# A change to a kernel

A Trainium2 kernel in Tile. Each change is traced through the code before it is run; then its result is given, and at the end why.

## The kernel

This version passes the check below.

~~~python
from contextlib import ExitStack
import concourse.bass as bass
import concourse.tile as tile
from concourse import mybir
from concourse.bass import ts
from concourse.masks import make_identity
from concourse._compat import with_exitstack
F32 = mybir.dt.float32
BF16 = mybir.dt.bfloat16
F16 = mybir.dt.float16
I32 = mybir.dt.int32
AF = mybir.ActivationFunctionType
ALU = mybir.AluOpType
AX = mybir.AxisListType
PSUM = bass.MemoryType.PSUM
DRAM = bass.MemoryType.DRAM
SP = mybir.EngineType.SP
LN_EPS = 1e-5
DEN_EPS = 1e-8
FLT_MAX = 3.4028234663852886e38
@with_exitstack
def rwkv_moe_block(
    ctx: ExitStack,
    tc: tile.TileContext,
    x: bass.AP,
    time_decay: bass.AP,
    time_mix_k: bass.AP,
    time_mix_v: bass.AP,
    time_mix_r: bass.AP,
    wkT: bass.AP,
    wvT: bass.AP,
    wrT: bass.AP,
    woT: bass.AP,
    ln_g: bass.AP,
    ln_b: bass.AP,
    w1: bass.AP,
    b1: bass.AP,
    w2: bass.AP,
    b2: bass.AP,
    w_router: bass.AP,
    b_router: bass.AP,
    out: bass.AP,
):
    nc = tc.nc
    P = 128
    B, T, C = x.shape
    E, _, H = w1.shape
    K = 2
    NC = C // P
    NH = H // P
    TB = 512
    NS = TB // P
    NTOK = B * T
    NB = NTOK // TB
    BPS = T // TB
    NT = NTOK // P
    NU = K * NT + E - 1
    NSING = E + 1
    NPAIR = (NU - NSING) // 2
    assert 2 * NPAIR + NSING == NU
    NW = NPAIR + NSING
    KMAX = (NU + 1) // 2
    NFULL = -((E * (2 * P - 1) - K * NTOK) // (2 * P))
    ROW = C + 2 * E
    HEAD = 4
    HT = NT // 2
    x_rows = x.rearrange("b t d -> (b t) d")
    x_t = x.rearrange("b (n p) d -> p (b n) d", p=P)
    out_rows = out.rearrange("b t d -> (b t) d")
    const = ctx.enter_context(tc.tile_pool(name="const", bufs=1))
    dram = ctx.enter_context(tc.tile_pool(name="dram", bufs=1, space=DRAM))
    small = ctx.enter_context(tc.tile_pool(name="small", bufs=2))
    kvr_pool = ctx.enter_context(tc.tile_pool(name="kvr", bufs=HEAD))
    mixes = ctx.enter_context(tc.tile_pool(name="mixes", bufs=2))
    ps_h = ctx.enter_context(tc.tile_pool(name="ps_h", bufs=2, space=PSUM))
    ps_y = ctx.enter_context(tc.tile_pool(name="ps_y", bufs=2, space=PSUM))
    ps_a = ctx.enter_context(tc.tile_pool(name="ps_a", bufs=2, space=PSUM))
    ps_t = ctx.enter_context(tc.tile_pool(name="ps_t", bufs=2, space=PSUM))
    table = dram.tile([NTOK, ROW], F32, name="table")
    acc = dram.tile([NTOK + 2 * P, C], F32, name="acc")
    table_t = table.rearrange("(n p) r -> p n r", p=P)
    acc_t = acc[0:NTOK, :].rearrange("(n p) d -> p n d", p=P)
    routing = ctx.enter_context(ExitStack())
    rout = routing.enter_context(tc.tile_pool(name="rout", bufs=1))
    xpool = routing.enter_context(tc.tile_pool(name="xpool", bufs=1))
    hmix = routing.enter_context(tc.tile_pool(name="hmix", bufs=5))
    fronts = routing.enter_context(ExitStack())
    rpool = fronts.enter_context(tc.tile_pool(name="rpool", bufs=2, side="right"))
    xts = []
    def load_x(b):
        t = rpool.tile([P, NS, C], F32, tag="x", bufs=4, name=f"x_{b}")
        nc.sync.dma_start(t, x_t[:, ts(b, NS), :])
        xts.append(t)
    load_x(0)
    NV = 6
    n_rows = E * NH + NV * NC
    rows = rpool.tile([n_rows, P], F32, bufs=1, name="rows")
    vectors = (
        time_decay,
        time_mix_k.rearrange("a b c -> (a b c)"),
        time_mix_v.rearrange("a b c -> (a b c)"),
        time_mix_r.rearrange("a b c -> (a b c)"),
        ln_g,
        ln_b,
    )
    nc.sync.dma_start(rows[0 : E * NH, :], b1.rearrange("e (c p) -> (e c) p", p=P))
    for i, v in enumerate(vectors):
        r0 = E * NH + i * NC
        nc.sync.dma_start(rows[r0 : r0 + NC, :], v.rearrange("(c p) -> c p", p=P))
    wr_sb = const.tile([P, NC, E], F32, name="wr_sb")
    nc.sync.dma_start(wr_sb, w_router.rearrange("(c p) e -> p c e", p=P))
    br_bc = const.tile([P, E], F32, name="br_bc")
    nc.sync.dma_start(br_bc, b_router.rearrange("(a e) -> a e", a=1).to_broadcast([P, E]))
    load_x(1)
    load_x(2)
    load_x(3)
    ident = const.tile([P, P], F32, name="ident")
    make_identity(nc, ident)
    upper = const.tile([P, P], BF16, name="upper")
    nc.gpsimd.memset(upper, 1.0)
    nc.gpsimd.affine_select(
        out=upper, in_=upper, compare_op=ALU.is_gt, fill=0.0, base=0,
        pattern=[[1, P]], channel_multiplier=-1,
    )
    power = const.tile([P, 2, 2 * NS], F32, name="power")
    nc.vector.memset(power[:, 0, :], -0.5)
    nc.vector.memset(power[:, 1, :], 0.5)
    prio = rout.tile([P, HT, E], F32, name="prio")
    for e in range(E):
        nc.vector.memset(prio[:, :, e : e + 1], float(E - e))
    ones = const.tile([P, P], BF16, name="ones")
    nc.vector.memset(ones, 1.0)
    restart = rout.tile([P, E, NT], F32, name="restart")
    nc.vector.memset(restart, 1.0)
    nc.vector.memset(restart[:, :, 0:1], 0.0)
    restart3 = rout.tile([P, 3, E], F32, name="restart3")
    nc.vector.memset(restart3, 1.0)
    nc.vector.memset(restart3[:, :, 0:1], 0.0)
    def count(nm, n, dtype=F32, base=0, step=1, chan=0, pool=rout):
        t = pool.tile([P, n], dtype, name=nm)
        nc.gpsimd.iota(
            t, [[step, n]], base=base, channel_multiplier=chan,
            allow_small_or_imprecise_dtypes=True,
        )
        return t
    lo_iota = count("lo_iota", P, F16)
    hi_iota = count("hi_iota", NU, F16)
    e_iota = count("e_iota", E)
    k_iota = count("k_iota", KMAX)
    s_iota = count("s_iota", NSING, base=NSING - 1, step=-1)
    u_iota = count("u_iota", NSING, base=2 * NPAIR)
    token = count("token", NT, F16, base=-NTOK // 2, step=P, chan=1)
    rest_row = rout.tile([P, NU], F32, name="rest_row")
    nc.gpsimd.iota(
        rest_row[:, 0 : NU - 1].rearrange("p (a b) -> p a b", b=2), [[0, NU // 2], [P, 2]],
        base=NTOK, channel_multiplier=1, allow_small_or_imprecise_dtypes=True,
    )
    nc.gpsimd.iota(
        rest_row[:, NU - 1 : NU], [[0, 1]], base=NTOK, channel_multiplier=1,
        allow_small_or_imprecise_dtypes=True,
    )
    less = rout.tile([P, NU], F32, name="less")
    nc.gpsimd.tensor_scalar(less, rest_row, float(-NTOK // 2), 0.0, ALU.add, ALU.add)
    zero = rout.tile([P, C], F32, name="zero")
    nc.gpsimd.memset(zero, 0.0)
    sd2 = const.tile([P, NT], F32, name="sd2")
    sps = [ps_y.tile([P, HT, E], F32, tag="py", name=f"sp{h}") for h in range(2)]
    kvr = [None] * NB
    rrs, mrrs, xaTs = [None] * NB, [None] * NB, [None] * NB
    def stats(blocks):
        n = len(blocks) * NS
        b0 = blocks[0]
        def mk(nm, shape):
            return small.tile(shape, F32, tag=f"{nm}{n}", name=f"{nm}_{b0}")
        st = mk("st", [P, n, 6])
        mv = mk("mv", [P, n, 2])
        for i in range(n):
            nc.vector.bn_stats(st[:, i, :], xts[b0 + i // NS][:, i % NS, :])
            nc.vector.bn_aggr(mv[:, i, :], st[:, i, :])
        mean, var = mv[:, :, 0], mv[:, :, 1]
        g = nc.gpsimd
        rs = mk("rs", [P, n])
        ve = mk("ve", [P, n])
        g.tensor_scalar(ve, var, LN_EPS, 0.0, ALU.add, ALU.add)
        g.tensor_tensor(rs, ve, power[:, 0, 0:n], ALU.pow)
        v2 = mk("v2", [P, n])
        g.tensor_tensor(v2, var, rs, ALU.mult)
        g.tensor_tensor(v2, v2, rs, ALU.mult)
        rr = mk("rr", [P, n])
        g.tensor_scalar(v2, v2, LN_EPS, 0.0, ALU.add, ALU.add)
        g.tensor_tensor(rr, v2, power[:, 0, 0:n], ALU.pow)
        g.tensor_tensor(rr, rr, rs, ALU.mult)
        mrr = mk("mrr", [P, n])
        g.tensor_tensor(mrr, mean, rr, ALU.mult)
        g.tensor_scalar(mrr, mrr, -1.0, 0.0, ALU.mult, ALU.add)
        s2 = sd2[:, b0 * NS : b0 * NS + n]
        g.tensor_tensor(s2, v2, power[:, 1, 0:n], ALU.pow)
        for i, b in enumerate(blocks):
            rrs[b], mrrs[b] = rr[:, ts(i, NS)], mrr[:, ts(i, NS)]
    x2s = [None] * NB
    def normed(b):
        xt = xts[b]
        x2 = x2s[b] = rpool.tile([P, NS, C], F32, tag="x2", name=f"x2_{b}")
        for t in range(NS):
            r, m = rrs[b][:, t : t + 1], mrrs[b][:, t : t + 1]
            if t % 2:
                nc.gpsimd.tensor_scalar(x2[:, t, :], xt[:, t, :], r, m, ALU.mult, ALU.add)
            else:
                nc.scalar.activation(x2[:, t, :], xt[:, t, :], AF.Identity, bias=m, scale=r)
        nc.sync.dma_start(table_t[:, ts(b, NS), 0:C], x2)
    x2Ts = [None] * NB
    def turned(b):
        x2 = x2s[b]
        x2T = x2Ts[b] = rpool.tile([P, NC, TB], F32, tag="x2T", name=f"x2T_{b}")
        home = xpool if b < HEAD else const
        xaT = xaTs[b] = home.tile([P, NC, TB + 1], F32, name=f"xaT_{b}")
        if b % BPS == 0:
            nc.gpsimd.memset(xaT[:, :, 0:1], 0.0)
        else:
            nc.gpsimd.tensor_copy(xaT[:, :, 0:1], xaTs[b - 1][:, :, TB : TB + 1])
        for c in range(NC):
            tp = ps_t.tile([P, TB], F32, tag="pt", name=f"tp_{b}_{c}")
            for t in range(NS):
                nc.tensor.transpose(tp[:, ts(t, P)], x2[:, t, ts(c, P)], ident)
            nc.scalar.copy(x2T[:, c, :], tp)
            nc.scalar.activation(
                xaT[:, c, 1 : TB + 1], tp, AF.Identity, bias=vec(5, c), scale=vec(4, c)
            )
    def routed(b):
        for t in range(NS):
            i = b * NS + t
            for c in range(NC):
                nc.tensor.matmul(
                    sps[i // HT][:, i % HT, :], x2Ts[b][:, c, ts(t, P)], wr_sb[:, c, :],
                    start=(c == 0), stop=(c == NC - 1),
                )
    head_mixes = []
    def blend(b):
        now, last = xaTs[b][:, :, 1 : TB + 1], xaTs[b][:, :, 0:TB]
        dx = mixes.tile([P, NC, TB], F32, tag="dx", bufs=1, name=f"dx_{b}")
        nc.gpsimd.tensor_tensor(dx, now, last, ALU.subtract)
        ms = []
        for i in range(3):
            pool = hmix if b < HEAD and len(head_mixes) % 7 < 5 else mixes
            head_mixes.append(0)
            m = pool.tile([P, NC, TB], F32, tag="mix", name=f"mix{i}_{b}")
            for c in range(NC):
                nc.vector.scalar_tensor_tensor(
                    m[:, c, :], dx[:, c, :], vec(1 + i, c), last[:, c, :], ALU.mult, ALU.add
                )
            ms.append(m)
            yield ms
        return
    def project(b, ms, i, o):
        if kvr[b] is None:
            kvr[b] = kvr_pool.tile([P, 3, NC, TB], F32, tag="kvr", name=f"kvr_{b}")
        w, f, sign = ((wk_sb, AF.Exp, 1.0), (wv_sb, AF.Copy, 1.0), (wrr_sb, AF.Exp, -1.0))[i]
        p = ps_a.tile([P, TB], F32, tag="pa", name=f"p{i}_{b}_{o}")
        for c in range(NC):
            nc.tensor.matmul(
                p, w[:, c, ts(o, P)], ms[i][:, c, :], start=(c == 0), stop=(c == NC - 1)
            )
        nc.scalar.activation(kvr[b][:, i, o, :], p, f, scale=sign)
    def rt(nm, shape=(P, NT, E), dtype=F32, tag=None):
        return rout.tile(list(shape), dtype, tag=tag or nm, name=nm)
    score, rest, cand = rt("score"), rt("rest"), rt("cand", (P, HT, E))
    hot1, hot2 = rt("hot1"), rt("hot2")
    m1, m2, top = rt("m1", (P, NT)), rt("m2", (P, NT)), rt("top", (P, HT))
    hot = rt("hot", (P, E, NT), BF16)
    def bt(ap, n=NT):
        return ap.unsqueeze(2).to_broadcast([P, n, E])
    def be(ap):
        return ap.unsqueeze(2).to_broadcast([P, E, NT])
    def first_best(s, m, h):
        nc.vector.tensor_reduce(m, s, AX.X, ALU.max)
        nc.vector.tensor_tensor(cand, s, bt(m, HT), ALU.is_equal)
        nc.vector.tensor_tensor(cand, cand, prio, ALU.mult)
        nc.vector.tensor_reduce(top, cand, AX.X, ALU.max)
        nc.vector.tensor_tensor(h, cand, bt(top, HT), ALU.is_equal)
    def best_two(half):
        t = slice(half * HT, (half + 1) * HT)
        s = score[:, t, :]
        nc.vector.tensor_tensor(s, sps[half], bt(sd2[:, t], HT), ALU.mult)
        nc.vector.tensor_tensor(
            s, s, br_bc.unsqueeze(1).to_broadcast([P, HT, E]), ALU.add
        )
        nc.vector.tensor_scalar_max(s, s, 0.0)
        first_best(s, m1[:, t], hot1[:, t, :])
        flat = "p t e -> p (t e)"
        nc.vector.scalar_tensor_tensor(
            rest[:, t, :].rearrange(flat), hot1[:, t, :].rearrange(flat), -FLT_MAX,
            s.rearrange(flat), ALU.mult, ALU.add,
        )
        first_best(rest[:, t, :], m2[:, t], hot2[:, t, :])
        nc.vector.tensor_tensor(
            hot[:, :, t].rearrange("p e t -> p t e"), hot1[:, t, :], hot2[:, t, :], ALU.add
        )
    order = ctx.enter_context(tc.manual_schedule())
    stats([0])
    colp = ps_t.tile([P, n_rows], F32, tag="pt", name="colp")
    nc.tensor.transpose(colp, rows, ident[:n_rows, :n_rows])
    cols = const.tile([P, n_rows], F32, name="cols")
    nc.vector.tensor_copy(cols, colp)
    b1cols = dram.tile([E, P, NH], F32, name="b1cols")
    def vec(i, c):
        j = E * NH + i * NC + c
        return cols[:, j : j + 1]
    normed(0)
    stats([1])
    nc.sync.dma_start(
        b1cols.rearrange("e p h -> p e h"),
        cols[:, 0 : E * NH].rearrange("p (e h) -> p e h", e=E),
    )
    attn_w = []
    for nm, src in (("wk", wkT), ("wv", wvT), ("wr", wrT), ("wo", woT)):
        t = const.tile([P, NC, C], F32, name=nm)
        nc.sync.dma_start(t, src.rearrange("(c p) o -> p c o", p=P))
        attn_w.append(t)
    wk_sb, wv_sb, wrr_sb, wo_sb = attn_w
    turned(0)
    normed(1)
    stats([2, 3])
    load_x(4)
    load_x(5)
    turned(1)
    routed(0)
    td = const.tile([P, NC], F32, name="td")
    nc.scalar.activation(td, cols[:, E * NH : E * NH + NC], AF.Exp)
    blends = [None] * NB
    normed(2)
    turned(2)
    routed(1)
    normed(3)
    stats([4, 5])
    for blends[0] in blend(0):
        pass
    load_x(6)
    load_x(7)
    turned(3)
    routed(2)
    normed(4)
    turned(4)
    routed(3)
    normed(5)
    stats([6, 7])
    best_two(0)
    turned(5)
    routed(4)
    normed(6)
    turned(6)
    routed(5)
    normed(7)
    for blends[1] in blend(1):
        pass
    turned(7)
    routed(6)
    routed(7)
    nc.sync.dma_start(acc[0:NTOK, :], x_rows)
    for i in range(2):
        nc.sync.dma_start(acc[NTOK + i * P : NTOK + (i + 1) * P, :], zero)
    fronts.close()
    gpool = ctx.enter_context(tc.tile_pool(name="gpool", bufs=3, side="right"))
    wpool = ctx.enter_context(tc.tile_pool(name="wpool", bufs=2, side="right"))
    def filler():
        for b in range(HEAD):
            if blends[b] is None:
                gen = blend(b)
            for i in range(3):
                if blends[b] is None or len(blends[b]) <= i:
                    blends[b] = next(gen)
                for o in range(NC):
                    project(b, blends[b], i, o)
                    yield
    fill = filler()
    def some(n):
        for _ in range(n):
            next(fill, None)
    some(4)
    best_two(1)
    pre = ps_t.tile([P, 2, E * NT], F32, tag="pt", name="pre")
    hot_flat = hot.rearrange("p e t -> p (e t)")
    nc.tensor.matmul(pre[:, 0, :], upper, hot_flat, start=True, stop=True)
    nc.tensor.matmul(pre[:, 1, :], ones, hot_flat, start=True, stop=True)
    diff = rt("diff", (P, NT))
    nc.gpsimd.tensor_tensor(diff, m2, m1, ALU.subtract)
    e2 = rt("e2", (P, NT))
    nc.scalar.activation(e2, diff, AF.Exp)
    tot = rt("tot", (P, NT))
    nc.gpsimd.tensor_scalar(tot, e2, 1.0, 0.0, ALU.add, ALU.add)
    some(3)
    cum = rt("cum", (P, E, NT))
    cum_flat = cum.rearrange("p e t -> p (e t)")
    nc.vector.tensor_tensor_scan(
        cum_flat, restart.rearrange("p e t -> p (e t)"), pre[:, 1, :], 0.0, ALU.mult, ALU.add
    )
    ni = rt("ni", (P, 3, E), I32)
    nc.vector.tensor_copy(ni[:, 0, :], cum[:, :, NT - 1])
    rank = rt("rank", (P, E, NT))
    rank_flat = rank.rearrange("p e t -> p (e t)")
    nc.vector.tensor_tensor(rank_flat, cum_flat, pre[:, 1, :], ALU.subtract)
    nc.vector.tensor_scalar(ni[:, 1, :], ni[:, 0, :], 8, None, ALU.logical_shift_right)
    nc.vector.tensor_scalar(ni[:, 2, :], ni[:, 0, :], 2 * P - 1, None, ALU.bitwise_and)
    nc.vector.tensor_tensor(rank_flat, rank_flat, pre[:, 0, :], ALU.add)
    fhs = rt("fhs", (P, 3, E))
    rem = rt("rem", (P, E))
    nc.vector.tensor_copy(fhs[:, 0, :], ni[:, 1, :])
    nc.vector.tensor_copy(rem, ni[:, 2, :])
    g1 = rt("g1", (P, NT))
    nc.vector.reciprocal(g1, tot)
    nc.vector.tensor_scalar(fhs[:, 1, :], rem, float(P + 1), None, ALU.is_ge)
    nc.vector.scalar_tensor_tensor(
        fhs[:, 2, :], rem, 1.0, fhs[:, 1, :], ALU.is_ge, ALU.subtract
    )
    fcum = rt("fcum", (P, 3, E))
    nc.vector.tensor_tensor_scan(
        fcum.rearrange("p a e -> p (a e)"), restart3.rearrange("p a e -> p (a e)"),
        fhs.rearrange("p a e -> p (a e)"), 0.0, ALU.mult, ALU.add,
    )
    fbef = rt("fbef", (P, 3, E))
    nc.vector.tensor_tensor(fbef, fcum, fhs, ALU.subtract)
    full = fcum[:, 0, E - 1 : E]
    base_h = rt("base_h", (P, E))
    nc.vector.tensor_scalar(base_h, fbef[:, 1, :], full, float(2 * P), ALU.add, ALU.mult)
    base_s = rt("base_s", (P, E))
    nc.vector.tensor_scalar(
        base_s, fbef[:, 2, :], float(-P), float(P * (NU - 1)), ALU.mult, ALU.add
    )
    base_f = rt("base_f", (P, E))
    nc.vector.tensor_scalar(base_f, fbef[:, 0, :], float(2 * P), None, ALU.mult)
    thr = rt("thr", (P, E))
    nc.vector.tensor_scalar(thr, fhs[:, 0, :], float(2 * P), None, ALU.mult)
    nc.vector.tensor_tensor(base_h, base_h, base_s, ALU.subtract)
    nc.vector.tensor_tensor(base_h, base_h, fhs[:, 1, :], ALU.mult)
    nc.vector.tensor_tensor(base_h, base_h, base_s, ALU.add)
    delta = rt("delta", (P, E))
    nc.vector.scalar_tensor_tensor(
        delta, fcum[:, 0, :], float(-2 * P), base_h, ALU.mult, ALU.add
    )
    pos = rt("pos", (P, E, NT))
    nc.vector.tensor_tensor(pos, rank, be(thr), ALU.is_ge)
    nc.vector.tensor_tensor(pos, pos, be(delta), ALU.mult)
    nc.vector.tensor_tensor(pos, pos, rank, ALU.add)
    nc.vector.tensor_tensor(pos, pos, be(base_f), ALU.add)
    some(5)
    g2 = rt("g2", (P, NT))
    nc.gpsimd.tensor_tensor(g2, e2, g1, ALU.mult)
    r1, r2 = rt("r1", tag="cum"), rt("r2", tag="rank")
    nc.gpsimd.tensor_tensor(r1, hot1, bt(g1), ALU.mult)
    nc.gpsimd.tensor_tensor(r2, hot2, bt(g2), ALU.mult)
    rw = rt("rw", (P, NT, 2 * E))
    nc.gpsimd.tensor_tensor(rw[:, :, 0:E], r2, r1, ALU.add)
    nc.gpsimd.tensor_copy(rw[:, :, E : 2 * E], bt(sd2))
    nc.sync.dma_start(table_t[:, :, C:ROW], rw)
    posk = rt("posk", (P, K, NT))
    for k, h in enumerate((hot1, hot2)):
        at = rt(f"at{k}", tag=("score", "rest")[k])
        nc.vector.tensor_tensor(at, pos.rearrange("p e t -> p t e"), h, ALU.mult)
        nc.vector.tensor_reduce(posk[:, k, :], at, AX.X, ALU.add)
    posi = rt("posi", (P, K * NT), I32)
    nc.vector.tensor_copy(posi, posk.rearrange("p k t -> p (k t)"))
    half = rt("half", (P, 2, K * NT), I32)
    nc.vector.tensor_scalar(half[:, 0, :], posi, P - 1, None, ALU.bitwise_and)
    nc.vector.tensor_scalar(half[:, 1, :], posi, 7, None, ALU.logical_shift_right)
    lohi = rt("lohi", (P, 2, K * NT), F16)
    nc.vector.tensor_copy(lohi, half)
    lo, hi = lohi[:, 0, :], lohi[:, 1, :]
    whose_i = const.tile([P, NW], I32, name="whose_i")
    mine = const.tile([P, NW, E], F32, name="mine")
    def holds(nm, places, limits):
        n, k = places.shape[1], limits.shape[1]
        c = rt(f"{nm}_c", (P, n, k))
        nc.vector.tensor_tensor(
            c, places.unsqueeze(2).to_broadcast([P, n, k]),
            limits.unsqueeze(1).to_broadcast([P, n, k]), ALU.is_ge,
        )
        r = rt(f"{nm}_r", (P, n))
        nc.vector.tensor_reduce(r, c, AX.X, ALU.add)
        return r
    def experts_of_places():
        limits = rt("limits", (P, 2, E))
        nc.vector.tensor_copy(limits[:, 0, :], fcum[:, 0, :])
        nc.vector.tensor_scalar(limits[:, 1, :], fcum[:, 1, :], full, None, ALU.add)
        by_pair = holds("by_pair", k_iota, limits.rearrange("p a e -> p (a e)"))
        by_single = holds("by_single", s_iota, fcum[:, 2, :])
        after = rt("after", (P, KMAX))
        nc.vector.tensor_scalar(after, k_iota, full, float(-E), ALU.is_ge, ALU.mult)
        nc.vector.tensor_tensor(by_pair, by_pair, after, ALU.add)
        whose = rt("whose", (P, NW))
        nc.vector.tensor_copy(whose[:, 0:NPAIR], by_pair[:, 0:NPAIR])
        split = rt("split", (P, NSING))
        used = rt("used", (P, 1))
        nc.vector.tensor_scalar(used, limits[:, 1, E - 1 : E], 2.0, None, ALU.mult)
        nc.vector.tensor_scalar(split, u_iota, used, None, ALU.is_lt)
        n = KMAX - NPAIR
        part = rt("part", (P, 2 * n))
        nc.vector.tensor_copy(
            part.rearrange("p (a b) -> p a b", b=2),
            by_pair[:, NPAIR:KMAX].unsqueeze(2).to_broadcast([P, n, 2]),
        )
        part = part[:, 0:NSING]
        nc.vector.tensor_tensor(part, part, by_single, ALU.subtract)
        nc.vector.tensor_tensor(part, part, split, ALU.mult)
        nc.vector.tensor_tensor(whose[:, NPAIR:NW], part, by_single, ALU.add)
        nc.vector.tensor_scalar_min(whose, whose, float(E - 1))
        nc.vector.tensor_copy(whose_i, whose)
        nc.vector.tensor_tensor(
            mine, whose.unsqueeze(2).to_broadcast([P, NW, E]),
            e_iota.unsqueeze(1).to_broadcast([P, NW, E]), ALU.is_equal,
        )
    inv = ps_y.tile([P, 2 * NU], F32, tag="py", name="inv")
    opool = routing.enter_context(tc.tile_pool(name="opool", bufs=2))
    CH = 8
    for i0 in range(0, K * NT, CH):
        a = opool.tile([P, CH, P], F16, tag="oh_a", name=f"oh_a_{i0}")
        nc.vector.tensor_tensor(
            a, lo_iota.unsqueeze(1).to_broadcast([P, CH, P]),
            lo[:, i0 : i0 + CH].unsqueeze(2).to_broadcast([P, CH, P]), ALU.is_equal,
        )
        bq = opool.tile([P, 2, CH, NU], F16, tag="oh_b", name=f"oh_b_{i0}")
        nc.vector.tensor_tensor(
            bq[:, 0], hi_iota.unsqueeze(1).to_broadcast([P, CH, NU]),
            hi[:, i0 : i0 + CH].unsqueeze(2).to_broadcast([P, CH, NU]), ALU.is_equal,
        )
        nc.gpsimd.tensor_tensor(
            bq[:, 1], bq[:, 0],
            token[:, i0 % NT : i0 % NT + CH].unsqueeze(2).to_broadcast([P, CH, NU]), ALU.mult,
        )
        if i0 == 2 * CH:
            experts_of_places()
        some(1)
        for i in range(CH):
            nc.tensor.matmul(
                inv.rearrange("p (a u) -> p a u", a=2), a[:, i, :], bq[:, :, i, :],
                start=(i0 + i == 0), stop=(i0 + i == K * NT - 1),
            )
    invs = rt("invs", (P, 2, NU))
    nc.vector.tensor_copy(invs, inv.rearrange("p (a u) -> p a u", a=2))
    empty = rt("empty", (P, NU))
    nc.vector.tensor_tensor(empty, invs[:, 0, :], less, ALU.mult)
    row = rt("row", (P, NU))
    nc.vector.tensor_tensor(row, invs[:, 1, :], empty, ALU.subtract)
    into = const.tile([P, NU], I32, name="into")
    nc.vector.tensor_tensor(into, row, rest_row, ALU.add)
    frm = const.tile([P, NU], I32, name="frm")
    nc.vector.tensor_scalar_min(frm, into, float(NTOK - 1))
    some(8)
    routing.close()
    a1 = ctx.enter_context(tc.tile_pool(name="a1", bufs=1))
    a2 = ctx.enter_context(tc.tile_pool(name="a2", bufs=2))
    hpool = ctx.enter_context(tc.tile_pool(name="hpool", bufs=2 * NH))
    before = {}
    def scans(b, o):
        first = b % BPS == 0
        ek, v = kvr[b][:, 0, o, :], kvr[b][:, 1, o, :]
        decay = td[:, o : o + 1].to_broadcast([P, TB])
        d = a2.tile([P, TB], F32, tag=f"den{o}", name=f"den_{b}_{o}")
        n = a2.tile([P, TB], F32, tag=f"num{o}", name=f"num_{b}_{o}")
        last = [0.0 if first else t[:, TB - 1 : TB] for t in before.get(o, (None, None))]
        nc.vector.tensor_tensor_scan(d, decay, ek, 0.0 if first else last[0], ALU.mult, ALU.add)
        kv = a1.tile([P, TB], F32, tag="kv", name=f"kv_{b}_{o}")
        nc.vector.tensor_tensor(kv, ek, v, ALU.mult)
        nc.vector.tensor_tensor_scan(n, decay, kv, 0.0 if first else last[1], ALU.mult, ALU.add)
        before[o] = (d, n)
    zs = {}
    def gated(b, o):
        if o == 0:
            zs[b] = a1.tile([P, NC, TB], F32, tag="z", name=f"z_{b}")
        d, n = before[o]
        er = kvr[b][:, 2, o, :]
        dn = a1.tile([P, TB], F32, tag="dn", name=f"dn_{b}_{o}")
        nc.vector.tensor_scalar(dn, d, DEN_EPS, None, ALU.add)
        nc.vector.scalar_tensor_tensor(dn, er, 1.0, dn, ALU.add, ALU.mult)
        nc.vector.reciprocal(dn, dn)
        nc.vector.tensor_tensor(zs[b][:, o, :], n, dn, ALU.mult)
    def attended(b):
        z = zs[b]
        o_sb = a1.tile([P, NS, C], F32, tag="o_sb", name=f"o_sb_{b}")
        for t in range(NS):
            op = ps_a.tile([P, C], F32, tag="pa", name=f"op_{b}_{t}")
            for c in range(NC):
                nc.tensor.matmul(
                    op, z[:, c, ts(t, P)], wo_sb[:, c, :], start=(c == 0), stop=(c == NC - 1)
                )
            nc.scalar.copy(o_sb[:, t, :], op)
        return o_sb
    seq = []
    for i in range(NSING):
        seq += [NPAIR - 1 - i, NPAIR + i]
    SW = len(seq)
    seq += list(range(NPAIR - NSING - 1, -1, -1))
    assert len(seq) == NW and seq[SW] < NFULL
    def units(w):
        return [2 * w, 2 * w + 1] if w < NPAIR else [NPAIR + w]
    weights, rows_of, xTs, gates = {}, {}, {}, {}
    def load_weights(s):
        if s >= NW:
            return
        w = seq[s]
        ev = nc.values_load(
            whose_i[0:1, w : w + 1], engines=[SP], min_val=0, max_val=E - 1,
            skip_runtime_bounds_check_because="held to the experts by a minimum above",
        )
        b1_sb = wpool.tile([P, NH], F32, tag="b1", name=f"b1_{s}")
        nc.sync.dma_start(b1_sb, b1cols[bass.ds(ev, 1)].rearrange("a p h -> p (a h)"))
        w1_sb = wpool.tile([P, NC, H], F32, tag="w1", name=f"w1_{s}")
        nc.sync.dma_start(w1_sb, w1[bass.ds(ev, 1)].rearrange("a (c p) h -> p (a c) h", p=P))
        b2_sb = wpool.tile([P, C], F32, tag="b2", name=f"b2_{s}")
        nc.sync.dma_start(b2_sb, b2[bass.ds(ev, 1), :].to_broadcast([P, C]))
        w2_sb = wpool.tile([P, NH, C], F32, tag="w2", name=f"w2_{s}")
        nc.sync.dma_start(w2_sb, w2[bass.ds(ev, 1)].rearrange("a (c p) d -> p (a c) d", p=P))
        weights[s] = (w1_sb, b1_sb, w2_sb, b2_sb)
    def gather(s):
        if s >= NW:
            return
        rows_of[s] = []
        for i, u in enumerate(units(seq[s])):
            g = gpool.tile([P, ROW], F32, tag=f"xg{i}", name=f"xg_{s}_{i}")
            nc.gpsimd.indirect_dma_start(
                out=g, out_offset=None, in_=table,
                in_offset=bass.IndirectOffsetOnAxis(ap=frm[:, u : u + 1], axis=0),
                bounds_check=NTOK - 1,
            )
            rows_of[s].append(g)
    def unnorm(s):
        if s >= NW:
            return
        gates[s] = []
        for i, g in enumerate(rows_of[s]):
            nc.vector.tensor_scalar(
                g[:, 0:C], g[:, 0:C], g[:, C + E : C + E + 1], None, ALU.mult
            )
        for i, g in enumerate(rows_of[s]):
            gm = small.tile([P, E], F32, tag=f"gm{i}", name=f"gm_{s}_{i}")
            nc.vector.tensor_tensor(gm, g[:, C : C + E], mine[:, seq[s], :], ALU.mult)
            gate = small.tile([P, 1], F32, tag=f"gate{i}", bufs=3, name=f"gate_{s}_{i}")
            nc.vector.tensor_reduce(gate, gm, AX.X, ALU.add)
            gates[s].append(gate)
    def turn(s):
        if s >= NW:
            return
        n = len(rows_of[s]) * P
        xp = ps_t.tile([P, NC, n], F32, tag="pt", name=f"xp_{s}")
        for i, g in enumerate(rows_of[s]):
            for c in range(NC):
                nc.tensor.transpose(xp[:, c, ts(i, P)], g[:, ts(c, P)], ident)
        xT = xTs[s] = gpool.tile([P, NC, n], F32, tag="xT", bufs=2, name=f"xT_{s}")
        nc.vector.tensor_copy(xT, xp)
    def first_product(s):
        w1_sb, b1_sb = weights[s][0:2]
        xT = xTs[s]
        n = xT.shape[2]
        hs = []
        for j in range(NH):
            hp = ps_h.tile([P, n], F32, tag="ph", name=f"hp_{s}_{j}")
            for c in range(NC):
                nc.tensor.matmul(
                    hp, w1_sb[:, c, ts(j, P)], xT[:, c, :], start=(c == 0), stop=(c == NC - 1)
                )
            h = hpool.tile([P, 2 * P], F32, tag="h", name=f"h_{s}_{j}")
            nc.scalar.activation(h[:, 0:n], hp, AF.Relu, bias=b1_sb[:, j : j + 1])
            hs.append(h)
        return hs
    def second_product(s, hs, i):
        w2_sb, b2_sb = weights[s][2:4]
        u = units(seq[s])[i]
        yp = ps_y.tile([P, C], F32, tag="py", name=f"yp_{s}_{i}")
        for j in range(NH):
            nc.tensor.matmul(
                yp, hs[j][:, ts(i, P)], w2_sb[:, j, :], start=(j == 0), stop=(j == NH - 1)
            )
        y = gpool.tile([P, C], F32, tag="y", bufs=5, name=f"y_{s}_{i}")
        nc.vector.tensor_tensor(y, yp, b2_sb, ALU.add)
        nc.vector.tensor_scalar(y, y, gates[s][i], None, ALU.mult)
        to, last = (acc, NTOK + 2 * P - 1) if s < SW else (out_rows, NTOK - 1)
        return nc.gpsimd.indirect_dma_start(
            out=to, out_offset=bass.IndirectOffsetOnAxis(ap=into[:, u : u + 1], axis=0),
            in_=y, in_offset=None, bounds_check=last, compute_op=ALU.add,
        )
    load_weights(0)
    gather(0)
    gather(1)
    unnorm(0)
    turn(0)
    for s in range(NW):
        load_weights(s + 1)
        gather(s + 2)
        unnorm(s + 1)
        hs = first_product(s)
        b, o = divmod(s, NC)
        if b < NB:
            scans(b, o)
        turn(s + 1)
        if b < NB:
            gated(b, o)
        nxt = HEAD + (s - 3) // 2
        if s % 2 == 1 and HEAD <= nxt < NB:
            for i, ms in enumerate(blend(nxt)):
                for oo in range(NC):
                    project(nxt, ms, i, oo)
        n = len(units(seq[s]))
        adds = [second_product(s, hs, i) for i in range(n)]
        if n == 2:
            tc.declare_no_dep(
                adds[1].ins, adds[0].ins.name,
                reason="a pair's two units hold different tokens",
            )
        if b < NB and o == NC - 1:
            o_sb = attended(b)
            nc.gpsimd.dma_start(acc_t[:, ts(b, NS), :], o_sb, accum_op=ALU.add)
        if s == SW - 1:
            nc.sync.dma_start(out_rows, acc[0:NTOK, :])
_P = "L0_attn_"
_F = "L0_ffn_"
_INS = [
    _P + "x", _P + "time_decay", _P + "time_mix_k", _P + "time_mix_v", _P + "time_mix_r",
    _P + "Wk", _P + "Wv", _P + "Wr", _P + "Wo", _P + "ln_g", _P + "ln_b",
    _F + "W1", _F + "b1", _F + "W2", _F + "b2", _F + "Wr", _F + "br",
]
_TRANSPOSED = {_P + "Wk", _P + "Wv", _P + "Wr", _P + "Wo"}
def kernel(**inputs):
    import numpy as _np
    import concourse.bacc as _bacc
    import concourse.tile as _tile
    from concourse import mybir as _mybir
    from concourse.bass_utils import run_bass_kernel_spmd as _run
    nc = _bacc.Bacc("TRN2", target_bir_lowering=False, num_devices=1)
    arrays, args = {}, []
    for name in _INS:
        a = _np.asarray(inputs[name])
        a = _np.ascontiguousarray(a.T if name in _TRANSPOSED else a)
        arrays[f"in_{name}_dram"] = a
        args.append(
            nc.dram_tensor(
                f"in_{name}_dram", a.shape, _mybir.dt.from_np(a.dtype), kind="ExternalInput"
            ).ap()
        )
    shape = _np.asarray(inputs[_P + "x"]).shape
    o = nc.dram_tensor("out_0_dram", shape, _mybir.dt.float32, kind="ExternalOutput").ap()
    with _tile.TileContext(nc) as tc:
        rwkv_moe_block(tc, *args, o)
    r = _run(nc, [arrays], core_ids=[0])
    return r.results[0]["out_0_dram"]
~~~

## The check

Each version is built for the chip and then run in the instruction-level simulator with its race detector on. The run must end, and the outputs must be finite and agree with the reference within bounds. A version can fail by a data race, a semaphore race, a deadlock, NaN or inf, wrong values, a read of memory that it has not written, or a refusal by the build. The simulator fills memory that was never written with NaN and refuses most reads of bytes that still belong to an earlier tile. Tile gives a tile its slot at its first write; tiles of one tag take their slots in the order in which the code first writes them, while other ready work may be reordered; a deadlock over slots is found when the kernel is built. The race detector takes semaphore waits and drains, with what follows from them, as order. Queue order serves between TensorE's matmuls and transposes, except in the row-tile case below; on another engine it does not order a compute instruction's write after an earlier compute instruction's read, whatever the distance. It also counts as data races, when nothing orders them, two engines on one PSUM bank and 32-partition quadrant, reads included; two matmuls from different row tiles of one tiling mode into one bank and quadrant; and two Pool instructions in which different Q7 cores both read or both write the same 16 partitions, the cores being counted from each operand's start partition. A wait on an engine's compute instruction covers its earlier compute instructions. Most reads of SBUF or PSUM bytes last written under another tensor's name are refused, padding included.

## Change 1, to the kernel above

~~~diff
--- before.py
+++ after.py
@@ -62,7 +62,7 @@
     KMAX = (NU + 1) // 2
     NFULL = -((E * (2 * P - 1) - K * NTOK) // (2 * P))
     ROW = C + 2 * E
-    HEAD = 4
+    HEAD = 3
     HT = NT // 2
     x_rows = x.rearrange("b t d -> (b t) d")
     x_t = x.rearrange("b (n p) d -> p (b n) d", p=P)
@@ -71,7 +71,7 @@
     dram = ctx.enter_context(tc.tile_pool(name="dram", bufs=1, space=DRAM))
     small = ctx.enter_context(tc.tile_pool(name="small", bufs=2))
     kvr_pool = ctx.enter_context(tc.tile_pool(name="kvr", bufs=HEAD))
-    mixes = ctx.enter_context(tc.tile_pool(name="mixes", bufs=2))
+    mixes = ctx.enter_context(tc.tile_pool(name="mixes", bufs=3))
     ps_h = ctx.enter_context(tc.tile_pool(name="ps_h", bufs=2, space=PSUM))
     ps_y = ctx.enter_context(tc.tile_pool(name="ps_y", bufs=2, space=PSUM))
     ps_a = ctx.enter_context(tc.tile_pool(name="ps_a", bufs=2, space=PSUM))
@@ -82,13 +82,12 @@
     acc_t = acc[0:NTOK, :].rearrange("(n p) d -> p n d", p=P)
     routing = ctx.enter_context(ExitStack())
     rout = routing.enter_context(tc.tile_pool(name="rout", bufs=1))
-    xpool = routing.enter_context(tc.tile_pool(name="xpool", bufs=1))
-    hmix = routing.enter_context(tc.tile_pool(name="hmix", bufs=5))
+    hmix = routing.enter_context(tc.tile_pool(name="hmix", bufs=6))
     fronts = routing.enter_context(ExitStack())
     rpool = fronts.enter_context(tc.tile_pool(name="rpool", bufs=2, side="right"))
     xts = []
     def load_x(b):
-        t = rpool.tile([P, NS, C], F32, tag="x", bufs=4, name=f"x_{b}")
+        t = rpool.tile([P, NS, C], F32, tag="x", bufs=NB, name=f"x_{b}")
         nc.sync.dma_start(t, x_t[:, ts(b, NS), :])
         xts.append(t)
     load_x(0)
@@ -111,9 +110,14 @@
     nc.sync.dma_start(wr_sb, w_router.rearrange("(c p) e -> p c e", p=P))
     br_bc = const.tile([P, E], F32, name="br_bc")
     nc.sync.dma_start(br_bc, b_router.rearrange("(a e) -> a e", a=1).to_broadcast([P, E]))
-    load_x(1)
-    load_x(2)
-    load_x(3)
+    for b in range(1, NB):
+        load_x(b)
+    attn_w = []
+    for nm, src in (("wk", wkT), ("wv", wvT), ("wr", wrT), ("wo", woT)):
+        t = const.tile([P, NC, C], F32, name=nm)
+        nc.sync.dma_start(t, src.rearrange("(c p) o -> p c o", p=P))
+        attn_w.append(t)
+    wk_sb, wv_sb, wrr_sb, wo_sb = attn_w
     ident = const.tile([P, P], F32, name="ident")
     make_identity(nc, ident)
     upper = const.tile([P, P], BF16, name="upper")
@@ -143,8 +147,15 @@
             allow_small_or_imprecise_dtypes=True,
         )
         return t
-    lo_iota = count("lo_iota", P, F16)
-    hi_iota = count("hi_iota", NU, F16)
+    CH = 8
+    def ramp(nm, n):
+        t = rout.tile([P, n, CH], F16, name=nm)
+        nc.gpsimd.iota(
+            t, [[1, n], [0, CH]], base=0, channel_multiplier=0,
+            allow_small_or_imprecise_dtypes=True,
+        )
+        return t
+    lo_iota, hi_iota = ramp("lo_iota", P), ramp("hi_iota", NU)
     e_iota = count("e_iota", E)
     k_iota = count("k_iota", KMAX)
     s_iota = count("s_iota", NSING, base=NSING - 1, step=-1)
@@ -161,7 +172,7 @@
     )
     less = rout.tile([P, NU], F32, name="less")
     nc.gpsimd.tensor_scalar(less, rest_row, float(-NTOK // 2), 0.0, ALU.add, ALU.add)
-    zero = rout.tile([P, C], F32, name="zero")
+    zero = rpool.tile([P, C], F32, bufs=1, name="zero")
     nc.gpsimd.memset(zero, 0.0)
     sd2 = const.tile([P, NT], F32, name="sd2")
     sps = [ps_y.tile([P, HT, E], F32, tag="py", name=f"sp{h}") for h in range(2)]
@@ -179,31 +190,29 @@
             nc.vector.bn_aggr(mv[:, i, :], st[:, i, :])
         mean, var = mv[:, :, 0], mv[:, :, 1]
         g = nc.gpsimd
-        rs = mk("rs", [P, n])
-        ve = mk("ve", [P, n])
-        g.tensor_scalar(ve, var, LN_EPS, 0.0, ALU.add, ALU.add)
-        g.tensor_tensor(rs, ve, power[:, 0, 0:n], ALU.pow)
-        v2 = mk("v2", [P, n])
-        g.tensor_tensor(v2, var, rs, ALU.mult)
-        g.tensor_tensor(v2, v2, rs, ALU.mult)
+        w = mk("w", [P, n])
+        g.tensor_scalar(w, var, 1.0 + LN_EPS, LN_EPS * LN_EPS, ALU.mult, ALU.add)
         rr = mk("rr", [P, n])
-        g.tensor_scalar(v2, v2, LN_EPS, 0.0, ALU.add, ALU.add)
-        g.tensor_tensor(rr, v2, power[:, 0, 0:n], ALU.pow)
-        g.tensor_tensor(rr, rr, rs, ALU.mult)
+        g.tensor_tensor(rr, w, power[:, 0, 0:n], ALU.pow)
         mrr = mk("mrr", [P, n])
-        g.tensor_tensor(mrr, mean, rr, ALU.mult)
-        g.tensor_scalar(mrr, mrr, -1.0, 0.0, ALU.mult, ALU.add)
-        s2 = sd2[:, b0 * NS : b0 * NS + n]
-        g.tensor_tensor(s2, v2, power[:, 1, 0:n], ALU.pow)
+        g.tensor_scalar(mrr, mean, -1.0, 0.0, ALU.mult, ALU.add)
+        g.tensor_tensor(mrr, mrr, rr, ALU.mult)
+        def rest():
+            ve = mk("ve", [P, n])
+            g.tensor_scalar(ve, var, LN_EPS, 0.0, ALU.add, ALU.add)
+            g.tensor_tensor(ve, ve, power[:, 0, 0:n], ALU.pow)
+            g.tensor_tensor(w, w, power[:, 1, 0:n], ALU.pow)
+            g.tensor_tensor(sd2[:, b0 * NS : b0 * NS + n], ve, w, ALU.mult)
         for i, b in enumerate(blocks):
             rrs[b], mrrs[b] = rr[:, ts(i, NS)], mrr[:, ts(i, NS)]
+        return rest
     x2s = [None] * NB
     def normed(b):
         xt = xts[b]
         x2 = x2s[b] = rpool.tile([P, NS, C], F32, tag="x2", name=f"x2_{b}")
         for t in range(NS):
             r, m = rrs[b][:, t : t + 1], mrrs[b][:, t : t + 1]
-            if t % 2:
+            if t:
                 nc.gpsimd.tensor_scalar(x2[:, t, :], xt[:, t, :], r, m, ALU.mult, ALU.add)
             else:
                 nc.scalar.activation(x2[:, t, :], xt[:, t, :], AF.Identity, bias=m, scale=r)
@@ -212,8 +221,8 @@
     def turned(b):
         x2 = x2s[b]
         x2T = x2Ts[b] = rpool.tile([P, NC, TB], F32, tag="x2T", name=f"x2T_{b}")
-        home = xpool if b < HEAD else const
-        xaT = xaTs[b] = home.tile([P, NC, TB + 1], F32, name=f"xaT_{b}")
+        home = rpool if b < HEAD else const
+        xaT = xaTs[b] = home.tile([P, NC, TB + 1], F32, bufs=1, name=f"xaT_{b}")
         if b % BPS == 0:
             nc.gpsimd.memset(xaT[:, :, 0:1], 0.0)
         else:
@@ -226,22 +235,27 @@
             nc.scalar.activation(
                 xaT[:, c, 1 : TB + 1], tp, AF.Identity, bias=vec(5, c), scale=vec(4, c)
             )
+    s8s = [None] * NB
+    def scored(b):
+        p8 = ps_a.tile([E, TB], F32, tag="pa", name=f"p8_{b}")
+        for c in range(NC):
+            nc.tensor.matmul(
+                p8, wr_sb[:, c, :], x2Ts[b][:, c, :], start=(c == 0), stop=(c == NC - 1)
+            )
+        s8s[b] = rpool.tile([E, TB], F32, tag="s8", name=f"s8_{b}")
+        nc.scalar.copy(s8s[b], p8)
     def routed(b):
         for t in range(NS):
             i = b * NS + t
-            for c in range(NC):
-                nc.tensor.matmul(
-                    sps[i // HT][:, i % HT, :], x2Ts[b][:, c, ts(t, P)], wr_sb[:, c, :],
-                    start=(c == 0), stop=(c == NC - 1),
-                )
+            nc.tensor.transpose(sps[i // HT][:, i % HT, :], s8s[b][:, ts(t, P)], ident[:E, :E])
     head_mixes = []
     def blend(b):
         now, last = xaTs[b][:, :, 1 : TB + 1], xaTs[b][:, :, 0:TB]
         dx = mixes.tile([P, NC, TB], F32, tag="dx", bufs=1, name=f"dx_{b}")
-        nc.gpsimd.tensor_tensor(dx, now, last, ALU.subtract)
+        nc.vector.tensor_tensor(dx, now, last, ALU.subtract)
         ms = []
         for i in range(3):
-            pool = hmix if b < HEAD and len(head_mixes) % 7 < 5 else mixes
+            pool = hmix if b < HEAD and len(head_mixes) % 9 < 6 else mixes
             head_mixes.append(0)
             m = pool.tile([P, NC, TB], F32, tag="mix", name=f"mix{i}_{b}")
             for c in range(NC):
@@ -296,7 +310,7 @@
             hot[:, :, t].rearrange("p e t -> p t e"), hot1[:, t, :], hot2[:, t, :], ALU.add
         )
     order = ctx.enter_context(tc.manual_schedule())
-    stats([0])
+    sds = [stats([0])]
     colp = ps_t.tile([P, n_rows], F32, tag="pt", name="colp")
     nc.tensor.transpose(colp, rows, ident[:n_rows, :n_rows])
     cols = const.tile([P, n_rows], F32, name="cols")
@@ -306,68 +320,68 @@
         j = E * NH + i * NC + c
         return cols[:, j : j + 1]
     normed(0)
-    stats([1])
+    sds.append(stats([1]))
+    turned(0)
+    normed(1)
+    sds.append(stats([2, 3]))
+    scored(0)
+    turned(1)
+    td = const.tile([P, NC], F32, name="td")
+    nc.scalar.activation(td, cols[:, E * NH : E * NH + NC], AF.Exp)
+    normed(2)
+    normed(3)
+    sds.append(stats([4, 5]))
+    routed(0)
+    scored(1)
+    turned(2)
+    blends = [None] * NB
+    for blends[0] in blend(0):
+        pass
+    routed(1)
+    scored(2)
+    turned(3)
+    normed(4)
+    normed(5)
+    sds.append(stats([6, 7]))
+    routed(2)
+    scored(3)
+    turned(4)
+    for rest_of in sds[0:3]:
+        rest_of()
+    normed(6)
+    normed(7)
+    routed(3)
+    scored(4)
+    best_two(0)
+    for blends[1] in blend(1):
+        pass
+    turned(5)
+    routed(4)
+    scored(5)
+    turned(6)
+    for rest_of in sds[3:]:
+        rest_of()
+    for blends[2] in blend(2):
+        pass
+    routed(5)
+    scored(6)
+    turned(7)
+    routed(6)
+    scored(7)
+    routed(7)
     nc.sync.dma_start(
         b1cols.rearrange("e p h -> p e h"),
         cols[:, 0 : E * NH].rearrange("p (e h) -> p e h", e=E),
     )
-    attn_w = []
-    for nm, src in (("wk", wkT), ("wv", wvT), ("wr", wrT), ("wo", woT)):
-        t = const.tile([P, NC, C], F32, name=nm)
-        nc.sync.dma_start(t, src.rearrange("(c p) o -> p c o", p=P))
-        attn_w.append(t)
-    wk_sb, wv_sb, wrr_sb, wo_sb = attn_w
-    turned(0)
-    normed(1)
-    stats([2, 3])
-    load_x(4)
-    load_x(5)
-    turned(1)
-    routed(0)
-    td = const.tile([P, NC], F32, name="td")
-    nc.scalar.activation(td, cols[:, E * NH : E * NH + NC], AF.Exp)
-    blends = [None] * NB
-    normed(2)
-    turned(2)
-    routed(1)
-    normed(3)
-    stats([4, 5])
-    for blends[0] in blend(0):
-        pass
-    load_x(6)
-    load_x(7)
-    turned(3)
-    routed(2)
-    normed(4)
-    turned(4)
-    routed(3)
-    normed(5)
-    stats([6, 7])
-    best_two(0)
-    turned(5)
-    routed(4)
-    normed(6)
-    turned(6)
-    routed(5)
-    normed(7)
-    for blends[1] in blend(1):
-        pass
-    turned(7)
-    routed(6)
-    routed(7)
     nc.sync.dma_start(acc[0:NTOK, :], x_rows)
     for i in range(2):
         nc.sync.dma_start(acc[NTOK + i * P : NTOK + (i + 1) * P, :], zero)
     fronts.close()
     gpool = ctx.enter_context(tc.tile_pool(name="gpool", bufs=3, side="right"))
-    wpool = ctx.enter_context(tc.tile_pool(name="wpool", bufs=2, side="right"))
+    wpool = ctx.enter_context(tc.tile_pool(name="wpool", bufs=3, side="right"))
     def filler():
         for b in range(HEAD):
-            if blends[b] is None:
-                gen = blend(b)
             for i in range(3):
-                if blends[b] is None or len(blends[b]) <= i:
-                    blends[b] = next(gen)
                 for o in range(NC):
                     project(b, blends[b], i, o)
                     yield
@@ -375,7 +389,7 @@
     def some(n):
         for _ in range(n):
             next(fill, None)
-    some(4)
+    some(3)
     best_two(1)
     pre = ps_t.tile([P, 2, E * NT], F32, tag="pt", name="pre")
     hot_flat = hot.rearrange("p e t -> p (e t)")
@@ -387,7 +401,7 @@
     nc.scalar.activation(e2, diff, AF.Exp)
     tot = rt("tot", (P, NT))
     nc.gpsimd.tensor_scalar(tot, e2, 1.0, 0.0, ALU.add, ALU.add)
-    some(3)
+    some(2)
     cum = rt("cum", (P, E, NT))
     cum_flat = cum.rearrange("p e t -> p (e t)")
     nc.vector.tensor_tensor_scan(
@@ -441,7 +455,7 @@
     nc.vector.tensor_tensor(pos, pos, be(delta), ALU.mult)
     nc.vector.tensor_tensor(pos, pos, rank, ALU.add)
     nc.vector.tensor_tensor(pos, pos, be(base_f), ALU.add)
-    some(5)
+    some(4)
     g2 = rt("g2", (P, NT))
     nc.gpsimd.tensor_tensor(g2, e2, g1, ALU.mult)
     r1, r2 = rt("r1", tag="cum"), rt("r2", tag="rank")
@@ -509,28 +523,24 @@
         )
     inv = ps_y.tile([P, 2 * NU], F32, tag="py", name="inv")
     opool = routing.enter_context(tc.tile_pool(name="opool", bufs=2))
-    CH = 8
     for i0 in range(0, K * NT, CH):
-        a = opool.tile([P, CH, P], F16, tag="oh_a", name=f"oh_a_{i0}")
+        a = opool.tile([P, P, CH], F16, tag="oh_a", name=f"oh_a_{i0}")
+        cols_of = lo[:, i0 : i0 + CH].unsqueeze(1)
+        nc.vector.tensor_tensor(a, lo_iota, cols_of.to_broadcast([P, P, CH]), ALU.is_equal)
+        bq = opool.tile([P, 2, NU, CH], F16, tag="oh_b", name=f"oh_b_{i0}")
+        cols_of = hi[:, i0 : i0 + CH].unsqueeze(1)
         nc.vector.tensor_tensor(
-            a, lo_iota.unsqueeze(1).to_broadcast([P, CH, P]),
-            lo[:, i0 : i0 + CH].unsqueeze(2).to_broadcast([P, CH, P]), ALU.is_equal,
-        )
-        bq = opool.tile([P, 2, CH, NU], F16, tag="oh_b", name=f"oh_b_{i0}")
+            bq[:, 0], hi_iota, cols_of.to_broadcast([P, NU, CH]), ALU.is_equal
+        )
+        cols_of = token[:, i0 % NT : i0 % NT + CH].unsqueeze(1)
         nc.vector.tensor_tensor(
-            bq[:, 0], hi_iota.unsqueeze(1).to_broadcast([P, CH, NU]),
-            hi[:, i0 : i0 + CH].unsqueeze(2).to_broadcast([P, CH, NU]), ALU.is_equal,
-        )
-        nc.gpsimd.tensor_tensor(
-            bq[:, 1], bq[:, 0],
-            token[:, i0 % NT : i0 % NT + CH].unsqueeze(2).to_broadcast([P, CH, NU]), ALU.mult,
-        )
-        if i0 == 2 * CH:
-            experts_of_places()
-        some(1)
+            bq[:, 1], bq[:, 0], cols_of.to_broadcast([P, NU, CH]), ALU.mult
+        )
+        if i0 // CH % 2:
+            some(1)
         for i in range(CH):
             nc.tensor.matmul(
-                inv.rearrange("p (a u) -> p a u", a=2), a[:, i, :], bq[:, :, i, :],
+                inv.rearrange("p (a u) -> p a u", a=2), a[:, :, i], bq[:, :, :, i],
                 start=(i0 + i == 0), stop=(i0 + i == K * NT - 1),
             )
     invs = rt("invs", (P, 2, NU))
@@ -543,7 +553,8 @@
     nc.vector.tensor_tensor(into, row, rest_row, ALU.add)
     frm = const.tile([P, NU], I32, name="frm")
     nc.vector.tensor_scalar_min(frm, into, float(NTOK - 1))
-    some(8)
+    experts_of_places()
+    some(5)
     routing.close()
     a1 = ctx.enter_context(tc.tile_pool(name="a1", bufs=1))
     a2 = ctx.enter_context(tc.tile_pool(name="a2", bufs=2))
@@ -676,39 +687,44 @@
             out=to, out_offset=bass.IndirectOffsetOnAxis(ap=into[:, u : u + 1], axis=0),
             in_=y, in_offset=None, bounds_check=last, compute_op=ALU.add,
         )
-    load_weights(0)
     gather(0)
     gather(1)
+    load_weights(0)
+    load_weights(1)
     unnorm(0)
     turn(0)
+    ahead, last_o = None, None
     for s in range(NW):
-        load_weights(s + 1)
+        load_weights(s + 2)
         gather(s + 2)
         unnorm(s + 1)
         hs = first_product(s)
         b, o = divmod(s, NC)
+        if o == 0 and 1 <= b <= NB:
+            o_sb = attended(b - 1)
+            nc.gpsimd.dma_start(acc_t[:, ts(b - 1, NS), :], o_sb, accum_op=ALU.add)
         if b < NB:
             scans(b, o)
         turn(s + 1)
         if b < NB:
             gated(b, o)
-        nxt = HEAD + (s - 3) // 2
-        if s % 2 == 1 and HEAD <= nxt < NB:
-            for i, ms in enumerate(blend(nxt)):
+        if o == 1 and ahead is not None:
+            for i in range(3):
                 for oo in range(NC):
-                    project(nxt, ms, i, oo)
-        n = len(units(seq[s]))
-        adds = [second_product(s, hs, i) for i in range(n)]
-        if n == 2:
+                    project(ahead, blends[ahead], i, oo)
+            ahead = None
+        adds = [second_product(s, hs, i) for i in range(len(units(seq[s])))]
+        if len(adds) == 2:
             tc.declare_no_dep(
                 adds[1].ins, adds[0].ins.name,
                 reason="a pair's two units hold different tokens",
             )
-        if b < NB and o == NC - 1:
-            o_sb = attended(b)
-            nc.gpsimd.dma_start(acc_t[:, ts(b, NS), :], o_sb, accum_op=ALU.add)
+        if o == 0 and HEAD <= b + 2 < NB:
+            ahead = b + 2
+            for blends[ahead] in blend(ahead):
+                pass
         if s == SW - 1:
-            nc.sync.dma_start(out_rows, acc[0:NTOK, :])
+            nc.scalar.dma_start(out_rows, acc[0:NTOK, :])
 _P = "L0_attn_"
 _F = "L0_ffn_"
 _INS = [
~~~

### Trace

1. Hunks in order.
 - HEAD 4→3: kvr bufs 3, and `xaT` homes move.
 - mixes 2→3, hmix 5→6, xpool removed.
 - `x` bufs=NB; all x and attention-weight loads move early.
 - `lo_iota`/`hi_iota` become [P,n,CH] F16; `zero` moves to rpool.
 - `stats`: new formula, with `rest()` deferred over `mv`, `w`, `ve`.
 - `normed`: engine split. `turned`: `xaT` in rpool.
 - New `scored`: ps_a tag pa, tag s8. `routed` becomes transposes.
 - `blend`: dx on Vector, modulus 9.
 - Front order rewritten; filler simplified; `some` counts changed.
 - One-hots re-laid; `experts_of_places` moved.
 - wpool bufs 3; main-loop prefetch, `attended` and `ahead` shifted; the final copy issues from ACT.

2. Sizes. Eight blocks are named, so NB=8, NTOK=4096, NT=32. `xp` [P,NC,256] fp32 in one 2 KiB bank gives NC=2, C=256. `pre` in one bank gives E=8. Then NU=71, NSING=9, NPAIR=31, NW=40, SW=18. H is not printed; 8·NH+12 rows must fit 128 partitions.

3. Space, taking NH=8.
 - Left: const 32512, small 1600, kvr 36864, mixes 16384, hmix 24576, rout about 23360, opool 8640: 143936 B.
 - Right: gpool 15744 and wpool 3·17440=52320: 68064 B.
 - The sum is 212000 against about 208 KiB. It fits narrowly, though H is assumed.
 - During the front, rpool is 67168 B with no opool, which is smaller. After `routing.close()`, a1+a2+hpool take 45056 B, also smaller.

4. LayerNorm algebra. The old `rr` is (var/(var+e)+e)^-½·(var+e)^-½ = (var+e·var+e²)^-½. The new `w` is var(1+e)+e², so `rr` matches. `sd2` = (var+e)^-½·w^½ equals the old v2^½. Values agree to rounding.

5. Slots of `small`, which still has bufs=2. Tags end in n. For n=4 the users are stats([0]) and stats([1]): two tiles, two slots. For n=8 they are stats([2,3]), ([4,5]) and ([6,7]): three tiles of mv8, w8, rr8 and mrr8. Does any first tile have a reader after the third is written?
 - `rr`/`mrr` of [2,3] are read by normed(2) and normed(3), both before stats([6,7]). These close.
 - `mv` and `w` of [2,3] are read in `rest()`: `g.tensor_scalar(ve, var, ...)` and `g.tensor_tensor(w, w, power[:, 1, 0:n], ALU.pow)`. That closure is sds[2], called by `for rest_of in sds[0:3]`, which stands after `sds.append(stats([6,7]))`.

6. Follow it. `w_6` is first written by Pool: `g.tensor_scalar(w, var, 1.0 + LN_EPS, ...)`. It needs the slot of `w_2`, released only after rest() of [2,3], which is also Pool work and stands later in the code. Likewise Vector's `bn_aggr(mv[:, i, :], ...)` for `mv_6` needs `mv_2` released by that same rest(). In code order on Pool, stats([6,7]) stands before rest([2,3]) and waits for it: a cycle inside one queue.

7. Can reordering open the cycle? rest([2,3]) reads only finished tiles and writes `ve` and `sd2`, so a free scheduler could hoist it ahead of stats([6,7]). These lines stand under `order = ctx.enter_context(tc.manual_schedule())`, whose name says the written order is kept; its body is not printed. The former code released every n=8 tile before its third use, so it never needed hoisting. The cycle stands if order is kept.

8. x2, bufs=2. `x2_7` takes the slot of `x2_5`, and normed(7) stands before turned(5), the last reader. Across engines this need not be a cycle: turned(5)'s PE transposes need routed(3) and scored(4), fed by s8_3 and x2T_4, all earlier. If the builder places instructions in one linear order, this is a second stop; with per-engine order it only waits. The earlier pairs, such as normed(5) after turned(3), and normed(6) after turned(4), are in order.

9. `scored`/`routed`. p8 is [8,512] fp32, exactly one bank. `s8s` is copied by ACT before the transposes use it, with ident[:8,:8] as a matching identity. sps[0] is complete after routed(3), before best_two(0). x2T and s8 each have two slots, and every former reader stands before the reuse: turned(2) follows scored(0), and scored(2) follows routed(0).

10. One-hots. `a[:, :, i]` is [P,128] at step 8, and `bq[:, :, :, i]` covers 2·71=142 columns. Values 0..127, 0..70 and ±2048 are exact in F16. The operands are SBUF on Vector, so legal.

11. Filler. 3 blocks × 3 × 2 = 18 projections; the calls are 3+2+4+4+5=18. Mixes: 9 head tiles, six in hmix and three in mixes. The mixes tiles are used up before blend(3) writes at s=2.

12. Main loop. At s=2, b=1, so `ahead`=3, projected at s=3 into kvr_0's slot, last read at s=1. The last is b=5, `ahead`=7. attended(7) runs at s=16, before the copy at s=17. wpool: load_weights(s+2) takes the slot of s−1, already consumed. `whose_i` is written by `experts_of_places()` ahead of load_weights(0). `b1cols` is written before its reads.

13. Weighing. Values, banks and space show no fault. The first trouble is three live `w8`/`mv8` tiles in two slots, where Pool's own later instructions hold the release. The x2_7 wait follows. Unless work is hoisted under the manual schedule, the build should find a deadlock over slots. The remaining doubt is whether the scheduler hoists rest([2,3]).

Verdict before the run: it deadlocks (chance of passing: 27 in 100).

### Result

The version deadlocked.

~~~text
DeadlockException: Deadlock detected!
Tile mv_6_421 (needed by I-423, InstBNStatsAggregate from kernel.py::190) is waiting for a slot of tag 'mv8' of pool 'small' (bufs=2); all of that tag's slots are held by mv_2_260, mv_4_321.
If the tiles on a line above must be live at the same time, raise bufs= for their tag or give some of them another tag.
  line 755, in kernel: with _tile.TileContext(nc) as tc:
~~~

## Trying a fix

Steps 5 to 7 found this fault: mv_6_421 waits at I-423 for tag 'mv8' of pool 'small' (bufs=2), held by mv_2_260 and mv_4_321. The loop over `sds[0:3]` must stand before `stats([6, 7])`. Step 8's `x2_7` invites the same slip, so `normed(7)` goes behind `turned(5)`.

~~~diff
--- before.py
+++ after.py
@@ -343,12 +343,11 @@
     normed(4)
     normed(5)
+    for rest_of in sds[0:3]:
+        rest_of()
     sds.append(stats([6, 7]))
     routed(2)
     scored(3)
     turned(4)
-    for rest_of in sds[0:3]:
-        rest_of()
     normed(6)
-    normed(7)
     routed(3)
     scored(4)
@@ -357,4 +356,5 @@
         pass
     turned(5)
+    normed(7)
     routed(4)
     scored(5)
~~~

The deferred part of blocks 2 and 3 now releases `mv_2` and `w_2` before `mv_6` and `w_6` are written, and `x2_7` follows the last reader of `x2_5`. No tile grows, so the space total is unchanged. The tags x2T, s8, mix, kvr and z reuse slots only after their readers in the written order. What remains is a later fault that the deadlock hid. Chance of passing: 77 in 100.

The patched version passed the check.

The run confirms that the first hunk cures the slot deadlock in the build; the patched version was not run on a chip. "must stand before `stats([6, 7])`" is too strong: a third buffer for the tags `mv8` and `w8`, set in `mk`, would also give `mv_6` and `w_6` their slots. Neither hunk was run alone. The second does not touch the tags of the message; it gives up `normed(7)` ahead of `turned(5)`.

## Why change 1 failed

Tiles of one tag share its bufs slots, and a slot comes free only after the last use of its tile; the message, which names the tiles that hold the slots, fits this rule. Under `tc.manual_schedule()` the written order was evidently not changed to open the cycle. Before the change every read of `var` and `v2` lay inside `stats`, so those slots were free by the third use.

On a chip. The build stops while the instructions are being ordered, so no program exists and nothing reaches a chip.

The trace in hindsight. Steps 5 and 6 decided it. Step 7's list of what `rest()` writes is incomplete: it also rewrites `w` in place, which does not alter the argument. Step 7 left open whether hoisting could open the cycle, resting on the unprinted body of `manual_schedule`; the first result settles that it did not. Step 8's "a second stop" for `x2_7` is not settled by the patched version, which puts `normed(7)` behind `turned(5)`. Step 3's total of 212000 B rests on NH=8, which is not printed.

To carry over. When part of a helper is deferred into a closure called later, list the tiles that closure still reads or writes. For each tag, count the tiles first written from the oldest of these up to the call, and compare that number with the tag's bufs, especially under a manual schedule.
